# A change to a kernel

A Trainium2 kernel in raw Bass for eight cores. Each change is traced through the code before it is run; then its result is given, and at the end why.

## The inputs

From the reference program:

~~~python
kernel_name = 'mk_seq_postln_d2_jaxref_r8_5086c0'
~~~

The reference program's inputs, by name, type and shape, before any split over the cores:

~~~text
L0_attn_x: float32 [16, 256, 128]
L0_attn_log_A: float32 [128, 32]
L0_attn_B_w: float32 [32, 128]
L0_attn_B_b: float32 [32]
L0_attn_C_w: float32 [32, 128]
L0_attn_C_b: float32 [32]
L0_attn_D_skip: float32 [128]
L0_attn_dt_w: float32 [128, 128]
L0_attn_dt_b: float32 [128]
L0_ffn_w_freq_real: float32 [128, 128]
L0_ffn_w_freq_imag: float32 [128, 128]
L0_ffn_bias: float32 [128]
L1_attn_xk: float32 [4, 128, 128]
L1_attn_xv: float32 [4, 128, 128]
L1_attn_time_decay: float32 [128, 1]
L1_attn_time_first: float32 [128, 1]
L1_attn_time_mix_k: float32 [1, 1, 128]
L1_attn_time_mix_v: float32 [1, 1, 128]
L1_attn_time_mix_r: float32 [1, 1, 128]
L1_attn_Wk: float32 [128, 128]
L1_attn_Wv: float32 [128, 128]
L1_attn_Wr: float32 [128, 128]
L1_attn_Wo: float32 [128, 128]
L1_ffn_w_gate: float32 [352, 128]
L1_ffn_w_up: float32 [352, 128]
L1_ffn_w_down: float32 [128, 352]
~~~

## The kernel

This version passes the check below. Parts that the changes do not touch are left out, as marked.

~~~python
from contextlib import ExitStack
import numpy as np
import concourse.bass as bass
from concourse import mybir
F32 = mybir.dt.float32
BF16 = mybir.dt.bfloat16
I32 = mybir.dt.int32
ALU = mybir.AluOpType
ACT = mybir.ActivationFunctionType
AX = mybir.AxisListType
CORES = 8
P = 128
BATCH, SEQ = 16, 256
NSEQ = BATCH // CORES
T = NSEQ * SEQ
NT = T // P
TPS = SEQ // P
NST = 32
DL = P // NST
NG = P // DL
QD = P // 32
# ... lines 22 to 24 left out
QB = 16
WGU = 2 * NFT * P
WQN = WGU + FF
# ... lines 28 to 30 left out
X_STEPS = 9
LEAD = 3
HALF_DOWN = 1.0 - 2.0 ** -24
# ... lines 34 to 61 stand in the diff
TILES_TO = [s * TPS + t0 + n for s, t0, n in UNITS]
UNIT_OF = [u for u, (_, _, n) in enumerate(UNITS) for _ in range(n)]
# ... lines 64 to 70 stand in the diff
        def sem(name):
# ... lines 72 to 94 stand in the diff
        mfftC = sb("mfftC", [P, P])
        cb_rep = sb("cb_rep", [P, P])
        woc = sb("woc", [P, P])
# ... lines 98 to 103 left out
        wam = sb("wam", [P, WQN // QB])
        wsc = sb("wsc", [P, WQN // QB])
        wri = sb("wri", [P, WQN // QB])
        neg = sb("neg", [P, T])
# ... lines 108 to 116 stand in the diff
        hh = [sb(f"hh{i}", [P, T]) for i in range(NH)]
        pp = [sb(f"pp{i}", [P, T]) for i in range(NH)]
        def both(name, shape, dt=F32):
            return [sb(f"{name}{s}", shape, dt) for s in range(NSEQ)]
        yT = both("yT", [P, SEQ])
        squared = sb("squared", [P, 4, NSEQ, TPS, P])
# ... lines 123 to 157 left out
        hqT = tiles("hqT", [P, len(FCH) * P])
        ss4 = tiles("ss4", [P, 1])
        ve4 = tiles("ve4", [P, 1])
# ... lines 161 to 178 stand in the diff
        y_sb = sem("y_out"); l1_mm = sem("centred_product")
        sq1 = sem("norm1_squares"); rs1 = sem("norm1_rstd"); zc_ok = sem("fourier_rows")
        sq2 = sem("norm2_squares"); rs2 = sem("norm2_rstd"); x2_ok = sem("x2_rows")
        x2_tr = sem("x2_transposed"); x2T_ok = sem("x2_transposed_out")
        k_mm = sem("key_product"); v_mm = sem("value_product"); r_mm = sem("gate_product")
        k_min = sem("key_clamped"); kc_ok = sem("key_exp"); kce_ok = sem("key_first")
        kv_ok = sem("key_value"); kve_ok = sem("key_value_first"); sk_ok = sem("key_scan")
        skv_ok = sem("key_value_scan"); wk_ok = sem("denominator"); wkv_ok = sem("numerator")
        rec_ok = sem("denominator_inverse"); th_ok = sem("gate_tanh"); o1_ok = sem("gated_numerator")
        oT_ok = sem("time_mix"); z3_mm = sem("time_mix_rows")
        sq3 = sem("norm3_squares"); rs3 = sem("norm3_rstd"); x3_ok = sem("x3_rows")
        xq_v = sems("x_quant_vector"); xq_tr = sem("x_quant_transposed"); xqT_ok = sem("x_quant_out")
# ... lines 191 to 194 left out
        def blocks(a):
            return a.rearrange("p (b e) -> p b e", e=QB)
        def spread(s):
            return s.unsqueeze(2).to_broadcast([P, s.shape[1], QB])
        def seqs(a):
            return a.rearrange("p (s t) -> p s t", s=NSEQ)
        def tile(a, i):
            return a[:, i * P:(i + 1) * P]
        def cols(u):
            _, t0, n = UNITS[u]
            return slice(t0 * P, (t0 + n) * P)
# ... lines 206 to 231 stand in the diff
            sp.wait_ge(s_out, 16 * NT)
        @block.gpsimd
        def _(pool):
            nc.gpsimd.memset(nhalf[:, :], -0.5).then_inc(g_prep, 1)
            nc.gpsimd.memset(zeros[:, :], 0.0).then_inc(g_prep, 1)
            for s in range(NSEQ):
                nc.gpsimd.memset(x2T[s][:, 0:1], 0.0).then_inc(g_prep, 1)
                nc.gpsimd.memset(sk[s][:, 0:1], 0.0).then_inc(g_prep, 1)
# ... lines 240 to 257 stand in the diff
                nc.gpsimd.tensor_tensor(seqs(pp[i % NH][:, :]), seqs(hh[i % NH][:, :]), slots(crep, i),
                                        ALU.mult).then_inc(read_g, 1)
            def rsqrt(i, u, squares, done):
                s, t0, n = UNITS[u]
                w = slice(t0, t0 + n)
                pool.wait_ge(squares, TILES_TO[u])
                nc.gpsimd.tensor_scalar(ve[s][:, i, w], ss[s][:, i, w], 1.0 / P, LN_EPS, ALU.mult, ALU.add).then_inc(done, 1)
                pool.wait_ge(done, 2 * u + 1)
                nc.gpsimd.tensor_tensor(rstd[s][:, i, w], ve[s][:, i, w], nhalf[:, w], ALU.pow).then_inc(done, 1)
            def numerator(u):
# ... lines 268 to 270 left out
                nc.gpsimd.tensor_tensor(wkv[s][:, c], kve[s][:, c], skv[s][:, c], ALU.add).then_inc(wkv_ok, 1)
# ... lines 272 to 280 left out
            def requantise_h(t):
# ... lines 282 to 284 left out
                nc.gpsimd.tensor_tensor(blocks(hv[t][:, :]), blocks(hn[t][:, :]), spread(hsc[t][:, :]),
                                        ALU.mult).then_inc(h_g[t], 1)
            def back_on_scales(begin, end):
                c, b = slice(begin, end), slice(begin // QB, end // QB)
                pool.wait_ge(w_steps, 6)
                nc.gpsimd.tensor_tensor(wn[:, c], wn[:, c], wp[:, c], ALU.subtract).then_inc(w_pool, 1)
                pool.wait_ge(w_pool, 4 if begin else 2)
                nc.gpsimd.tensor_tensor(blocks(wq[:, c]), blocks(wn[:, c]), spread(wsc[:, b]), ALU.mult).then_inc(w_pool, 1)
            def rsqrt4(t):
                pool.wait_ge(sq4[t], 1)
                nc.gpsimd.tensor_scalar(ve4[t][:, :], ss4[t][:, :], 1.0 / P, LN_EPS, ALU.mult, ALU.add).then_inc(rs4_ok[t], 1)
                pool.wait_ge(rs4_ok[t], 1)
                nc.gpsimd.tensor_tensor(rs4[t][:, :], ve4[t][:, :], nhalf[:, 0:1], ALU.pow).then_inc(rs4_ok[t], 1)
            for i in range(NI):
# ... lines 299 to 304 stand in the diff
                    rsqrt(0, 0, sq1, rs1)
                if i == N0 + 6:
# ... lines 307 to 332 left out
        def _(act):
            def step(ins, name):
                prepared[name] = len(prepared) + 1
# ... lines 336 to 411 stand in the diff
                                              scale=cst[:, C_1MK + i:C_1MK + i + 1]), f'mix {2 * i + 1}')
            def gate_up_weights():
                for o, b, name, n in ((wgT, UP_BANK[0], 'wgT', 5), (wuT, G_BANK[0], 'wuT', 6)):
                    act.wait_ge(p_prep, n)
                    step(nc.scalar.activation(o[:, :], bank[b][:, 0:FF], ACT.Copy), name)
# ... lines 417 to 420 left out
            def y_out(u):
                s, c = UNITS[u][0], cols(u)
                act.wait_ge(red_ok, (B0, len(BATCHES))[s])
                nc.scalar.activation(yT[s][:, c], bank[Y_BANK[s]][:, c], ACT.Copy).then_inc(y_sb, 1)
# ... lines 425 to 445 left out
            def key(u):
# ... lines 447 to 450 left out
                nc.scalar.activation(kce[s][:, c], kc[s][:, c], ACT.Identity, bias=cst[:, C_EPS:C_EPS + 1],
                                     scale=cst[:, C_FIRST:C_FIRST + 1]).then_inc(kce_ok, 1)
# ... lines 453 to 465 left out
            def x3_rows(u):
                s = UNITS[u][0]
                act.wait_ge(rs3, 2 * u + 2)
                for k, t in enumerate(tiles_of(u)):
                    nc.scalar.activation(tile(x3[s][:, :], t), tile(bank[A_BANK[u]][:, :], k), ACT.Copy,
                                         scale=rstd[s][:, 2, t:t + 1]).then_inc(x3_ok, 1)
# ... lines 472 to 478 left out
            def h_out(t):
                act.wait_ge(h_tr[t], 1)
                nc.scalar.activation(hqT[t][:, 0:2 * P], bank[UP_BANK[t]][:, 0:2 * P], ACT.Copy).then_inc(hqT_ok[t], 1)
                nc.scalar.activation(hqT[t][0:96, 2 * P:3 * P], bank[UP_BANK[t]][0:96, 2 * P:3 * P], ACT.Copy).then_inc(hqT_ok[t], 1)
            def squares4(t):
                s, i = divmod(t, TPS)
# ... lines 485 to 487 left out
            def out_rows(t):
                act.wait_ge(rs4_ok[t], 2)
# ... lines 490 to 507 stand in the diff
                if i == N0 + 10:
                    x2_rows(0)
# ... lines 510 to 555 left out
            out_rows(2)
            out_rows(3)
# ... lines 558 to 588 stand in the diff
            def scan(i):
                dve.wait_ge(drive_ok, i + 1)
                dve.wait_ge(decay_ok, i + 1)
                if i >= NH:
                    dve.wait_ge(read_g, READ_COUNT[i - NH])
                nc.vector.tensor_tensor_scan(hh[i % NH][:, :], av[i % NB][:, :], bank[U_BANK[i % NU_BANK]][:, :], 0.0,
# ... lines 595 to 601 stand in the diff
                                        ALU.mult).then_inc(read_v, 1)
            def rounded_weights(step):
                if step == 0:
                    dve.wait_ge(w_pool, 1)
                    nc.vector.tensor_single_scalar(wp[:, :].bitcast(I32), wn[:, :].bitcast(I32), EXP_MASK,
                                                   ALU.bitwise_and).then_inc(w_steps, 1)
                if step == 1:
                    dve.wait_ge(w_steps, 4)
                    nc.vector.tensor_scalar(wp[:, :], wp[:, :], 1.0, MAGIC, ALU.max, ALU.mult).then_inc(w_steps, 1)
                if step == 2:
                    dve.wait_ge(w_steps, 5)
                    nc.vector.scalar_tensor_tensor(wn[:, :], wn[:, :], HALF_DOWN, wp[:, :], ALU.mult,
                                                   ALU.add).then_inc(w_steps, 1)
# ... lines 615 to 659 left out
            def quantise_x(u, begin, end):
                s, c = UNITS[u][0], cols(u)
                b = slice(c.start // QB, c.stop // QB)
                for step in range(begin, end):
# ... lines 664 to 667 left out
                    if step == 0:
                        ins = nc.vector.tensor_reduce(xam[s][:, b], blocks(x3[s][:, c]), AX.X, ALU.max,
                                                      apply_absolute_value=True)
# ... lines 671 to 688 left out
            def hidden(t, begin, end):
                for step in range(begin, end):
# ... lines 691 to 695 left out
                    if step == 1:
                        ins = nc.vector.tensor_reduce(ham[t][:, :], blocks(hv[t][:, :]), AX.X, ALU.max,
                                                      apply_absolute_value=True)
# ... lines 699 to 716 left out
            def regrid_h(t):
                dve.wait_ge(h_v[t], 7)
                nc.vector.tensor_tensor(hn[t][:, :], hn[t][:, :], hp[t][:, :], ALU.subtract).then_inc(h_g[t], 1)
            def rescale_h(t):
# ... lines 721 to 727 stand in the diff
            drive(1)
            for i in range(1, NI):
                if i + 1 < NI:
                    drive(i + 1)
# ... lines 732 to 737 stand in the diff
                        read(i)
                if i == N0 + 6:
# ... lines 740 to 786 left out
        def _(pe):
            def mm(o, lhsT, rhs, start=True, stop=True, **kw):
# ... lines 789 to 883 stand in the diff
                    mm(o[:, 2 * P:3 * P], mat[:, W_O, :], mat[:, W_CEN, :]).then_inc(p_prep, 1)
            def gate_up_transposes():
                pe.wait_ge(w_pool, 3)
                pe.wait_ge(x3_ok, TILES_TO[0])
                weights(bank[UP_BANK[0]], [(f, P, wq[0:n, j * P:(j + 1) * P], n) for j, (f, n) in enumerate(FCH)])
                weights(bank[G_BANK[0]], [(f, P, wq[0:n, (NFT + j) * P:(NFT + j + 1) * P], n) for j, (f, n) in enumerate(FCH)])
            def down_transposes():
                pe.wait_ge(w_pool, 5)
# ... lines 892 to 909 left out
            def product(i, o, u, done):
                s, c = UNITS[u][0], cols(u)
                mm(o, wmix[:, 2 * i, :], x2T[s][:, c.start + 1:c.stop + 1], True, False)
                mm(o, wmix[:, 2 * i + 1, :], x2T[s][:, c], False, True).then_inc(done, 1)
# ... lines 914 to 921 left out
            def gate_product(u):
                c = cols(u)
# ... lines 924 to 930 stand in the diff
                for k, t in enumerate(tiles_of(u)):
                    o = tile(bank[A_BANK[u]][:, :], k)
                    mm(o, x2T[s][:, 1 + t * P:1 + (t + 1) * P], mat[:, W_CEN, :], True, False)
# ... lines 934 to 943 left out
            def gate_up(t):
# ... lines 945 to 948 left out
                mm(bank[UP_BANK[t]][:, 0:FF], tile(xqT[s][:, :], i), wuT[:, :]).then_inc(gu_mm[t], 1)
# ... lines 950 to 954 left out
            def down(t):
# ... lines 956 to 958 left out
                mm(o, ident, tile(x3[s][:, :], i), True, False)
                pe.wait_ge(hqT_ok[t], 2)
                for j, (f, n) in enumerate(FCH):
# ... lines 962 to 984 stand in the diff
            keep_warm(4, Y_BANK[1])
            time_mix_rows(0)
            keep_warm(5, Y_BANK[1])
            x2_transpose(1)
            keep_warm(1, Y_BANK[1])
# ... lines 990 to 1022 left out
def constants():
    i = np.arange(P)
    ang = 2.0 * np.pi * ((i[:, None] * i[None, :]) % P) / P
    cos, sin = np.cos(ang), np.sin(ang)
    centre = np.eye(P) - 1.0 / P
# ... lines 1028 to 1038 stand in the diff
    log_a = a("L0_attn_log_A").reshape(QD, NG // QD, DL, NST).transpose(2, 3, 1, 0).reshape(P, NG)
    vecs = np.concatenate([col("L0_attn_dt_b"), rep("L0_attn_B_b"), rep("L0_attn_C_b"), col("L0_attn_D_skip"),
                           col("L1_attn_time_decay"), col("L1_attn_time_first"), col("L1_attn_time_mix_k"),
                           col("L1_attn_time_mix_v"), col("L1_attn_time_mix_r"), col("L0_ffn_bias"), log_a], axis=1)
    slots = {W_ID: ident, W_B: np.tile(a("L0_attn_B_w").T, (1, DL)),
             W_C: np.tile(a("L0_attn_C_w").T, (1, DL)), W_CEN: centre,
             W_FR: a("L0_ffn_w_freq_real"), W_FI: a("L0_ffn_w_freq_imag"), W_COS: cos, W_SIN: sin, W_NSIN: nsin,
             W_K: a("L1_attn_Wk").T, W_V: a("L1_attn_Wv").T, W_R: a("L1_attn_Wr").T, W_O: a("L1_attn_Wo")}
    mats = np.stack([slots[i] for i in range(NW)], axis=1)
    wq = np.zeros((P, WQN), np.float32)
    for i, n in enumerate(("L1_ffn_w_gate", "L1_ffn_w_up")):
# ... lines 1050 to 1068 stand in the diff
~~~

## The check

Each version is built for the chip and then run in the instruction-level simulator with its race detector on. The run must end, and the outputs must be finite and agree with the reference within bounds. A version can fail by a data race, a semaphore race, a deadlock, NaN or inf, wrong values, a read of memory that it has not written, or a refusal by the build. The simulator fills memory that was never written with NaN and refuses most reads of bytes that still belong to an earlier tile. The race detector takes semaphore waits and drains, with what follows from them, as order. Queue order serves between TensorE's matmuls and transposes, except in the row-tile case below; on another engine it does not order a compute instruction's write after an earlier compute instruction's read, whatever the distance. It also counts as data races, when nothing orders them, two engines on one PSUM bank and 32-partition quadrant, reads included; two matmuls from different row tiles of one tiling mode into one bank and quadrant; and two Pool instructions in which different Q7 cores both read or both write the same 16 partitions, the cores being counted from each operand's start partition. A wait on an engine's compute instruction covers its earlier compute instructions. Most reads of SBUF or PSUM bytes last written under another tensor's name are refused, padding included.

## Change 1, to the kernel above

~~~diff
--- before.py
+++ after.py
@@ -34,28 +34,27 @@
 MAGIC = 1.5 * 2.0 ** 22
 (V_DTB, V_BB, V_CB, V_D, V_DECAY, V_FIRST, V_MK, V_MV, V_MR, V_BIAS, V_LOGA) = range(11)
 NV = V_LOGA + NG
+F_DT, F_ID4 = NV, NV + P
+F_X = F_ID4 + 32
 (W_B, W_C, W_ID, W_FR, W_FI, W_COS, W_SIN, W_NSIN, W_K, W_V, W_R, W_O, W_CEN, W_G) = range(14)
 NW = W_CEN + 1
 (C_LAM0, C_FIRST, C_LAM, C_EPS, C_D1, C_1MK, C_1MV, C_1MR) = range(8)
-NF = 4
-NM = 8
+NGL = NG // QD
 NB, NH = 4, 8
-WHOLE = 8
-ITEMS = [[(g, 0), (g, 1)] for g in range(WHOLE)]
-ITEMS += [[(g, s), (g + 1, s)] for s in range(NSEQ) for g in range(WHOLE, NG, 2)]
+ITEMS = [(gl, q, s) for s in range(NSEQ) for gl in range(0, NGL, 2) for q in range(QD)]
 NI = len(ITEMS)
-N0 = NI - (NG - WHOLE) // 2
-BATCHES = [list(range(i, i + 4)) for i in range(0, WHOLE, 4)] + [[i, i + 1] for i in range(WHOLE, NI, 2)]
+N0 = NI // NSEQ
+BATCHES = [list(range(i, i + QD)) for i in range(0, NI, QD)]
 BATCH_OF = [b for b, items in enumerate(BATCHES) for _ in items]
 B0 = BATCH_OF[N0 - 1] + 1
 RED_LAG = 5
-VEC_READS = (3, 5, 7, 24, NI - 1)
+VEC_READS = (NI - 1,)
 READ_COUNT = [sum(j not in VEC_READS for j in range(i + 1)) for i in range(NI)]
 READ_COUNT_V = [sum(j in VEC_READS for j in range(i + 1)) for i in range(NI)]
 DT_BANK, U_BANK = (0, 1), (2, 3, 4)
 Y_BANK = (5, 6)
 NU_BANK = len(U_BANK)
-BC_BANK = (4, 7)
+Z_BANK, B_BC, C_BC = 1, 7, 4
 PREP_BANK = 7
 UNITS = [(0, 0, TPS)] + [(1, t, 1) for t in range(TPS)]
 NU = len(UNITS)
@@ -64,7 +63,7 @@
 A_BANK, B_BANK = (7, 0, 2), (4, 1, 3)
 V_BANK, V_COL = (Y_BANK[0], A_BANK[1], A_BANK[2]), (0, SEQ, SEQ)
 G_BANK, UP_BANK = (7, 4, 0, 2), (5, 6, 1, 3)
-def build(nc, first_in, mats, wq_in, pick_in, out):
+def build(nc, first_in, mats, wq_in, red_in, out):
     with ExitStack() as ctx:
         def sb(name, shape, dt=F32):
             return ctx.enter_context(nc.sbuf_tensor(name, shape, dt))
@@ -72,23 +71,20 @@
             return ctx.enter_context(nc.semaphore(name))
         def sems(name, n=NU):
             return [sem(f"{name}{i}") for i in range(n)]
-        first = sb("first", [P, T + NV + P])
-        xt, vec, w_dt = first[:, 0:T], first[:, T:T + NV], first[:, T + NV:]
+        first = sb("first", [P, F_X + T])
+        vec, w_dt, id4, xt = first[:, 0:NV], first[:, F_DT:F_DT + P], first[:, F_ID4:F_X], first[:, F_X:]
         mat = sb("mat", [P, NW + 1, P])
         ident = mat[:, W_ID, :]
         wq = sb("wq", [P, WQN])
-        pick = sb("pick", [P, 92])
-        id3, red = pick[0:96, 0:32], pick[:, 32:92]
-        idle = sb("idle", [P, SEQ], BF16)
+        red = sb("red", [P, 60])
+        idle = sb("idle", [P, T], BF16)
         cst = sb("cst", [P, 8])
         asc = sb("asc", [P, NG])
         zeros = sb("zeros", [P, SEQ])
         lam_row = sb("lam_row", [P, SEQ])
         nhalf = sb("nhalf", [P, TPS])
         diag = sb("diag", [P, P])
-        sel = sb("sel", [96, NG // QD, DL, NST], BF16)
-        selp = sb("selp", [P, (NM - NF) // QD, QD, DL, NST], BF16)
-        sel32 = sb("sel32", [P, NF // QD, QD, DL, NST])
+        sel = sb("sel", [P, NGL, DL, NST])
         biasb = sb("biasb", [P, P])
         pq = sb("pq", [P, 2, P])
         mfftT = sb("mfftT", [P, P])
@@ -108,9 +104,6 @@
         pos = sb("pos", [P, T])
         dtt = sb("dtt", [P, T])
         uu = sb("uu", [P, T])
-        rest = sb("rest", [P, 2, T])
-        part = sb("part", [P, 2, 3, T], BF16)
-        du3 = sb("du3", [96, 2, QD, T], BF16)
         brep = sb("brep", [P, T])
         crep = sb("crep", [P, T])
         av = [sb(f"av{i}", [P, T]) for i in range(NB)]
@@ -161,18 +154,15 @@
         rs4 = tiles("rs4", [P, 1])
         yo = tiles("yo", [P, P])
         bank = [ctx.enter_context(nc.psum_tensor(f"bank{i}", [P, T], F32)) for i in range(8)]
-        s_first = sem("x_vecs_dt_loaded"); s_bc = sem("bc_weights_identity_loaded")
-        s_sel = sem("selectors_loaded"); s_wq = sem("ffn_weights_loaded"); s_late = sem("late_mats_loaded")
+        s_first = sem("x0_vecs_dt_loaded"); s_bc = sem("bc_weights_loaded"); s_x1 = sem("x1_loaded")
+        s_id = sem("identity_loaded"); s_red = sem("reduction_loaded"); s_wq = sem("ffn_weights_loaded"); s_late = sem("late_mats_loaded")
         s_out = sem("out_stored")
         idle_ok = sem("idle_operand"); g_prep = sem("gpsimd_prep"); a_prep = sem("scalar_prep"); v_prep = sem("vector_prep")
         p_prep = sem("tensor_prep")
-        sel_ok = sem("selectors_gpsimd"); w_steps = sem("weight_quant_vector"); w_pool = sem("weight_quant_gpsimd")
-        dt_mm = sem("dt_product"); b_mm = sem("b_product"); c_mm = sem("c_product")
+        sel_v = sem("selectors_vector"); sel_g = sem("selectors_gpsimd"); w_steps = sem("weight_quant_vector"); w_pool = sem("weight_quant_gpsimd")
+        z_mm = sem("dt_product"); b_mm = sem("b_product"); c_mm = sem("c_product")
         sp_abs = sem("softplus_scalar"); sp_pos = sem("softplus_positive"); dt_ok = sem("dt_ready")
         u_ok = sem("u_ready"); b_ok = sem("b_ready"); c_ok = sem("c_ready")
-        hi_dt = sem("dt_parts_scalar"); hi_u = sem("u_parts_scalar")
-        lo_dt = sem("dt_parts_gpsimd"); lo_u = sem("u_parts_gpsimd")
-        moved = sem("parts_moved")
         dt_sp = sem("dt_spread"); u_sp = sem("u_spread"); decay_ok = sem("decay"); drive_ok = sem("drive")
         state_ok = sem("state"); read_g = sem("read_gpsimd"); read_v = sem("read_vector")
         red_ok = sem("batch_reduced")
@@ -206,26 +196,21 @@
         def tiles_of(u):
             _, t0, n = UNITS[u]
             return range(t0, t0 + n)
+        def seq_cols(s):
+            return slice(s * SEQ, (s + 1) * SEQ)
         def slots(a, i):
-            (_, s0), (_, s1) = ITEMS[i]
-            if s0 != s1:
-                return seqs(a[:, :])
-            return a[:, s0 * SEQ:(s0 + 1) * SEQ].unsqueeze(1).to_broadcast([P, 2, SEQ])
+            return a[:, seq_cols(ITEMS[i][2])].unsqueeze(1).to_broadcast([P, 2, SEQ])
         block = ctx.enter_context(nc.Block())
         prepared = {}
         @block.sync
         def _(sp):
-            sp.dma_start(first[:, :], first_in).then_inc(s_first, 16)
-            sp.dma_start(mat[:, W_B:W_ID + 1, :], mats[:, W_B:W_ID + 1, :]).then_inc(s_bc, 16)
+            sp.dma_start(first[:, 0:F_X + SEQ], first_in[:, 0:F_X + SEQ]).then_inc(s_first, 16)
+            sp.dma_start(mat[:, W_B:W_ID, :], mats[:, W_B:W_ID, :]).then_inc(s_bc, 16)
+            sp.dma_start(first[:, F_X + SEQ:], first_in[:, F_X + SEQ:]).then_inc(s_x1, 16)
+            sp.dma_start(ident, mats[:, W_ID, :]).then_inc(s_id, 16)
+            sp.dma_start(red[:, :], red_in).then_inc(s_red, 16)
             sp.dma_start(wq[:, :], wq_in).then_inc(s_wq, 16)
-            sp.dma_start(pick[:, :], pick_in).then_inc(s_sel, 16)
             sp.dma_start(mat[:, W_FR:NW, :], mats[:, W_FR:NW, :]).then_inc(s_late, 16)
-            for j, (done, u_done) in enumerate(((hi_dt, hi_u), (hi_dt, hi_u), (lo_dt, lo_u))):
-                sp.wait_ge(done, min(j + 1, 2))
-                sp.wait_ge(u_done, min(j + 1, 2))
-                for q in range(QD):
-                    sp.dma_start(du3[32 * j:32 * j + 32, :, q, :],
-                                 part[32 * q:32 * q + 32, :, j, :]).then_inc(moved, 16)
             for t in range(NT):
                 sp.wait_ge(yo_ok[t], 1)
                 sp.dma_start(out[t * P:(t + 1) * P, :], yo[t][:, :]).then_inc(s_out, 16)
@@ -240,18 +225,21 @@
                 nc.gpsimd.memset(skv[s][:, 0:1], 0.0).then_inc(g_prep, 1)
             for a in av:
                 nc.gpsimd.memset(seqs(a[:, :])[:, :, 0:1], 0.0).then_inc(g_prep, 1)
-            pool.wait_ge(s_sel, 16)
-            nc.gpsimd.tensor_scalar(sel[:, :, :, :], id3[:, :].rearrange("p (g d) -> p g d", d=DL).unsqueeze(3)
-                                    .to_broadcast([96, NG // QD, DL, NST]), 1.0, None, ALU.mult).then_inc(sel_ok, 1)
-            for k, (whole, hi, lo) in enumerate(((dtt, hi_dt, lo_dt), (uu, hi_u, lo_u))):
-                pool.wait_ge(hi, 1)
-                nc.gpsimd.tensor_tensor(rest[:, k, :], whole[:, :], part[:, k, 0, :], ALU.subtract).then_inc(lo, 1)
-            for k, (hi, lo) in enumerate(((hi_dt, lo_dt), (hi_u, lo_u))):
-                pool.wait_ge(hi, 2)
-                pool.wait_ge(lo, 1)
-                nc.gpsimd.tensor_tensor(part[:, k, 2, :], rest[:, k, :], part[:, k, 1, :], ALU.subtract).then_inc(lo, 1)
+            pool.wait_ge(s_first, 16)
+            nc.gpsimd.tensor_copy(sel[:, 2:, :, :], id4[:, 2 * DL:].rearrange("p (g d) -> p g d", d=DL).unsqueeze(3)
+                                  .to_broadcast([P, NGL - 2, DL, NST])).then_inc(sel_g, 1)
             pool.wait_ge(c_ok, 1)
+            def second_dt_u():
+                c = seq_cols(1)
+                pool.wait_ge(sp_pos, 2)
+                pool.wait_ge(sp_abs, 6)
+                nc.gpsimd.tensor_tensor(dtt[:, c], pos[:, c], neg[:, c], ALU.add).then_inc(dt_ok, 1)
+                pool.wait_ge(dt_ok, 2)
+                pool.wait_ge(s_x1, 16)
+                nc.gpsimd.tensor_tensor(uu[:, c], dtt[:, c], xt[:, c], ALU.mult).then_inc(u_ok, 1)
             def read(i):
+                if i == N0:
+                    pool.wait_ge(c_ok, 2)
                 pool.wait_ge(state_ok, i + 1)
                 if i >= NH:
                     pool.wait_ge(red_ok, BATCH_OF[i - NH] + 1)
@@ -299,6 +287,8 @@
                 if i not in VEC_READS:
                     read(i)
                 if i == 6:
+                    second_dt_u()
+                if i == 8:
                     pool.wait_ge(w_steps, 3)
                     nc.gpsimd.tensor_tensor(blocks(wn[:, :]), blocks(wq[:, :]), spread(wri[:, :]), ALU.mult).then_inc(w_pool, 1)
                 if i == N0 + 4:
@@ -336,76 +326,77 @@
                 ins.then_inc(a_prep, 1)
             nc.scalar.preload_act_table_set("natural_log_exp_and_others")
             act.wait_ge(s_first, 16)
-            step(nc.scalar.activation(cst[:, C_LAM0:C_LAM0 + 1], vec[:, V_DECAY:V_DECAY + 1], ACT.Exp), 'decay')
-            step(nc.scalar.activation(cst[:, C_FIRST:C_FIRST + 1], vec[:, V_FIRST:V_FIRST + 1], ACT.Exp), 'first')
             step(nc.scalar.activation(asc[:, :], vec[:, V_LOGA:V_LOGA + NG], ACT.Exp), 'minus A')
-            step(nc.scalar.activation(cst[:, C_D1:C_D1 + 1], vec[:, V_D:V_D + 1], ACT.Identity, bias=1.0), 'd plus 1')
-            step(nc.scalar.activation(cst[:, C_1MK:C_1MR + 1], vec[:, V_MK:V_MR + 1], ACT.Identity, scale=-1.0, bias=1.0), '1 - mix')
+            def softplus(s):
+                c = seq_cols(s)
+                z = bank[PREP_BANK if s else Z_BANK][:, 0:SEQ]
+                act.wait_ge(z_mm, s + 1)
+                nc.scalar.activation(neg[:, c], z, ACT.Abs, bias=vec[:, V_DTB:V_DTB + 1]).then_inc(sp_abs, 1)
+                act.wait_ge(sp_abs, 3 * s + 1)
+                nc.scalar.activation(neg[:, c], neg[:, c], ACT.Exp, scale=-1.0).then_inc(sp_abs, 1)
+                act.wait_ge(sp_abs, 3 * s + 2)
+                nc.scalar.activation(neg[:, c], neg[:, c], ACT.Ln, bias=1.0).then_inc(sp_abs, 1)
+            softplus(0)
             act.wait_ge(a_prep, prepared['minus A'])
             step(nc.scalar.activation(asc[:, :], asc[:, :], ACT.Copy, scale=-1.0), 'A')
-            act.wait_ge(dt_mm, 1)
-            nc.scalar.activation(neg[:, :], bank[DT_BANK[0]][:, :], ACT.Abs, bias=vec[:, V_DTB:V_DTB + 1]).then_inc(sp_abs, 1)
-            act.wait_ge(sp_abs, 1)
-            nc.scalar.activation(neg[:, :], neg[:, :], ACT.Exp, scale=-1.0).then_inc(sp_abs, 1)
-            act.wait_ge(sp_abs, 2)
-            nc.scalar.activation(neg[:, :], neg[:, :], ACT.Ln, bias=1.0).then_inc(sp_abs, 1)
-            act.wait_ge(b_mm, 1)
-            nc.scalar.activation(brep[:, :], bank[BC_BANK[0]][:, :], ACT.Identity,
-                                 bias=vec[:, V_BB:V_BB + 1]).then_inc(b_ok, 1)
-            act.wait_ge(c_mm, 1)
-            nc.scalar.activation(crep[:, :], bank[BC_BANK[1]][:, :], ACT.Identity,
-                                 bias=vec[:, V_CB:V_CB + 1]).then_inc(c_ok, 1)
-            act.wait_ge(s_bc, 16)
-            act.wait_ge(a_prep, prepared['d plus 1'])
-            step(nc.scalar.activation(diag[:, :], ident, ACT.Copy, scale=cst[:, C_D1:C_D1 + 1]), 'diag')
+            act.wait_ge(a_prep, prepared['A'])
             def decay(i):
                 act.wait_ge(dt_sp, i + 1)
                 if i >= NB:
                     act.wait_ge(state_ok, i - NB + 1)
-                (g0, s0), (g1, s1) = ITEMS[i]
+                gl, q, _ = ITEMS[i]
                 a, dt = seqs(av[i % NB][:, :]), seqs(bank[DT_BANK[i % 2]][:, :])
-                if g0 == g1:
-                    ins = nc.scalar.activation(a[:, :, 1:SEQ], dt[:, :, 1:SEQ], ACT.Exp, scale=asc[:, g0:g0 + 1])
-                else:
-                    nc.scalar.activation(a[:, 0, 1:SEQ], dt[:, 0, 1:SEQ], ACT.Exp, scale=asc[:, g0:g0 + 1])
-                    ins = nc.scalar.activation(a[:, 1, 1:SEQ], dt[:, 1, 1:SEQ], ACT.Exp, scale=asc[:, g1:g1 + 1])
+                for k in range(2):
+                    g = (gl + k) * QD + q
+                    ins = nc.scalar.activation(a[:, k, 1:SEQ], dt[:, k, 1:SEQ], ACT.Exp, scale=asc[:, g:g + 1])
                 ins.then_inc(decay_ok, 1)
-            def split_high():
-                act.wait_ge(dt_ok, 1)
-                nc.scalar.activation(part[:, 0, 0, :], dtt[:, :], ACT.Copy).then_inc(hi_dt, 1)
-                act.wait_ge(u_ok, 1)
-                nc.scalar.activation(part[:, 1, 0, :], uu[:, :], ACT.Copy).then_inc(hi_u, 1)
-            def split_middle_dt():
-                act.wait_ge(lo_dt, 1)
-                nc.scalar.activation(part[:, 0, 1, :], rest[:, 0, :], ACT.Copy).then_inc(hi_dt, 1)
-            def split_middle_u():
-                act.wait_ge(lo_u, 1)
-                nc.scalar.activation(part[:, 1, 1, :], rest[:, 1, :], ACT.Copy).then_inc(hi_u, 1)
+            def second_b_c():
+                c = seq_cols(1)
+                act.wait_ge(c_mm, 2)
+                nc.scalar.activation(brep[:, c], bank[PREP_BANK][:, 0:SEQ], ACT.Identity,
+                                     bias=vec[:, V_BB:V_BB + 1]).then_inc(b_ok, 1)
+                nc.scalar.activation(crep[:, c], bank[PREP_BANK][:, SEQ:T], ACT.Identity,
+                                     bias=vec[:, V_CB:V_CB + 1]).then_inc(c_ok, 1)
             def prep(g):
+                if g == 1:
+                    step(nc.scalar.activation(cst[:, C_D1:C_D1 + 1], vec[:, V_D:V_D + 1], ACT.Identity, bias=1.0), 'd plus 1')
+                    act.wait_ge(s_id, 16)
+                    act.wait_ge(a_prep, prepared['d plus 1'])
+                    step(nc.scalar.activation(diag[:, :], ident, ACT.Copy, scale=cst[:, C_D1:C_D1 + 1]), 'diag')
+                if g == 2:
+                    step(nc.scalar.activation(cst[:, C_LAM0:C_LAM0 + 1], vec[:, V_DECAY:V_DECAY + 1], ACT.Exp), 'decay')
+                    step(nc.scalar.activation(cst[:, C_FIRST:C_FIRST + 1], vec[:, V_FIRST:V_FIRST + 1], ACT.Exp), 'first')
+                    step(nc.scalar.activation(cst[:, C_1MK:C_1MR + 1], vec[:, V_MK:V_MR + 1], ACT.Identity, scale=-1.0, bias=1.0), '1 - mix')
                 if g == 4:
-                    act.wait_ge(a_prep, prepared['A'])
+                    softplus(1)
+                if g == 7:
+                    second_b_c()
+                if g == 8:
+                    act.wait_ge(a_prep, prepared['decay'])
                     step(nc.scalar.activation(cst[:, C_LAM:C_LAM + 1], cst[:, C_LAM0:C_LAM0 + 1], ACT.Exp, scale=-1.0), 'lam')
                     act.wait_ge(a_prep, prepared['lam'])
                     step(nc.scalar.activation(lam_row[:, :], zeros[:, :], ACT.Identity, bias=cst[:, C_LAM:C_LAM + 1]), 'lam row')
                     step(nc.scalar.activation(cst[:, C_EPS:C_EPS + 1], zeros[:, 0:1], ACT.Copy, bias=K_EPS), 'eps')
                     step(nc.scalar.activation(biasb[:, :], zeros[:, 0:P], ACT.Identity, bias=vec[:, V_BIAS:V_BIAS + 1]), 'bias')
-                if g == 9:
+                if g == 11:
                     act.wait_ge(p_prep, 1)
                     step(nc.scalar.activation(pq[:, :, :], bank[PREP_BANK][:, 0:2 * P].rearrange("p (a b) -> p a b", b=P),
                                               ACT.Copy, scale=1.0 / P), 'pq')
-                if g == 11:
+                if g == 13:
                     act.wait_ge(p_prep, 2)
                     step(nc.scalar.activation(mfftT[:, :], bank[PREP_BANK][:, 0:P], ACT.Copy), 'mfftT')
-                if g == 13:
+                if g == 15:
                     act.wait_ge(p_prep, 3)
                     step(nc.scalar.activation(mfftC[:, :], bank[PREP_BANK][:, 0:P], ACT.Copy), 'mfftC')
-                if g == 15:
+                if g == 17:
                     act.wait_ge(p_prep, 4)
                     step(nc.scalar.activation(mat[:, W_G, :], bank[PREP_BANK][:, 0:P], ACT.Copy), 'G')
                     step(nc.scalar.activation(cb_rep[:, :], bank[PREP_BANK][:, P:2 * P], ACT.Copy), 'cb')
                     step(nc.scalar.activation(woc[:, :], bank[PREP_BANK][:, 2 * P:3 * P], ACT.Copy, scale=0.5), 'woc')
                 if 9 <= g < 12:
                     i = g - 9
+                    if i == 0:
+                        act.wait_ge(s_late, 16)
                     step(nc.scalar.activation(wmix[:, 2 * i, :], mat[:, W_K + i, :], ACT.Copy,
                                               scale=vec[:, V_MK + i:V_MK + i + 1]), f'mix {2 * i}')
                     step(nc.scalar.activation(wmix[:, 2 * i + 1, :], mat[:, W_K + i, :], ACT.Copy,
@@ -490,18 +481,12 @@
                 nc.scalar.activation(yo[t][:, :], bank[G_BANK[t]][:, 0:P], ACT.Copy, scale=rs4[t][:, :]).then_inc(yo_ok[t], 1)
             for i in range(NI):
                 decay(i)
-                if i == 0:
-                    split_high()
-                if i == 1:
-                    split_middle_dt()
-                if i == 2:
-                    split_middle_u()
                 if i == N0 - 2:
                     nc.scalar.preload_act_table_set("exp_and_others")
                 prep(i)
-                if i == N0 + 4:
+                if i == N0 + 5:
                     y_out(0)
-                if i == N0 + 5:
+                if i == N0 + 6:
                     squares1(0)
                 if i == N0 + 9:
                     squares2(0)
@@ -558,31 +543,45 @@
         @block.vector
         def _(dve):
             nc.vector.memset(idle[:, :], 0.0).then_inc(idle_ok, 1)
-            dve.wait_ge(s_bc, 16)
-            for gl in range(NF // QD):
-                nc.vector.tensor_copy(sel32[:, gl, :, :, :], ident.rearrange("p (q d) -> p q d", q=QD)[:, :, DL * gl:DL * gl + DL]
-                                      .unsqueeze(3).to_broadcast([P, QD, DL, NST])).then_inc(v_prep, 1)
-            dve.wait_ge(s_wq, 16)
-            nc.vector.tensor_reduce(wam[:, :], blocks(wq[:, :]), AX.X, ALU.max,
-                                    apply_absolute_value=True).then_inc(w_steps, 1)
             dve.wait_ge(s_first, 16)
-            dve.wait_ge(sp_abs, 1)
-            nc.vector.tensor_scalar(pos[:, :], bank[DT_BANK[0]][:, :], vec[:, V_DTB:V_DTB + 1], 0.0,
-                                    ALU.add, ALU.max).then_inc(sp_pos, 1)
-            dve.wait_ge(sp_pos, 1)
-            dve.wait_ge(sp_abs, 3)
-            nc.vector.tensor_tensor(dtt[:, :], pos[:, :], neg[:, :], ALU.add).then_inc(dt_ok, 1)
-            dve.wait_ge(dt_ok, 1)
-            nc.vector.tensor_tensor(uu[:, :], dtt[:, :], xt[:, :], ALU.mult).then_inc(u_ok, 1)
-            dve.wait_ge(w_steps, 1)
-            nc.vector.tensor_scalar(wsc[:, :], wam[:, :], 1.0 / 6.0, 1e-12, ALU.mult, ALU.max).then_inc(w_steps, 1)
-            for gl in range((NM - NF) // QD):
-                nc.vector.tensor_copy(selp[:, gl, :, :, :], ident.rearrange("p (q d) -> p q d", q=QD)
-                                      [:, :, NF + DL * gl:NF + DL * gl + DL]
-                                      .unsqueeze(3).to_broadcast([P, QD, DL, NST])).then_inc(v_prep, 1)
-            dve.wait_ge(w_steps, 2)
-            nc.vector.reciprocal(wri[:, :], wsc[:, :]).then_inc(w_steps, 1)
+            nc.vector.tensor_copy(sel[:, 0:2, :, :], id4[:, 0:2 * DL].rearrange("p (g d) -> p g d", d=DL).unsqueeze(3)
+                                  .to_broadcast([P, 2, DL, NST])).then_inc(sel_v, 1)
+            def positive(s):
+                c = seq_cols(s)
+                dve.wait_ge(sp_abs, 3 * s + 1)
+                nc.vector.tensor_scalar(pos[:, c], bank[PREP_BANK if s else Z_BANK][:, 0:SEQ], vec[:, V_DTB:V_DTB + 1], 0.0,
+                                        ALU.add, ALU.max).then_inc(sp_pos, 1)
+            def first_b_c():
+                c = seq_cols(0)
+                dve.wait_ge(b_mm, 1)
+                nc.vector.tensor_scalar(brep[:, c], bank[B_BC][:, 0:SEQ], vec[:, V_BB:V_BB + 1], None,
+                                        ALU.add).then_inc(b_ok, 1)
+                dve.wait_ge(c_mm, 1)
+                nc.vector.tensor_scalar(crep[:, c], bank[C_BC][:, 0:SEQ], vec[:, V_CB:V_CB + 1], None,
+                                        ALU.add).then_inc(c_ok, 1)
+            def first_dt_u():
+                c = seq_cols(0)
+                dve.wait_ge(sp_pos, 1)
+                dve.wait_ge(sp_abs, 3)
+                nc.vector.tensor_tensor(dtt[:, c], pos[:, c], neg[:, c], ALU.add).then_inc(dt_ok, 1)
+                dve.wait_ge(dt_ok, 1)
+                nc.vector.tensor_tensor(uu[:, c], dtt[:, c], xt[:, c], ALU.mult).then_inc(u_ok, 1)
+            def weight_scales():
+                dve.wait_ge(s_wq, 16)
+                nc.vector.tensor_reduce(wam[:, :], blocks(wq[:, :]), AX.X, ALU.max,
+                                        apply_absolute_value=True).then_inc(w_steps, 1)
+                dve.wait_ge(w_steps, 1)
+                nc.vector.tensor_scalar(wsc[:, :], wam[:, :], 1.0 / 6.0, 1e-12, ALU.mult, ALU.max).then_inc(w_steps, 1)
+                dve.wait_ge(w_steps, 2)
+                nc.vector.reciprocal(wri[:, :], wsc[:, :]).then_inc(w_steps, 1)
+            positive(0)
+            first_b_c()
+            first_dt_u()
             def drive(i):
+                if i == 0:
+                    dve.wait_ge(b_ok, 1)
+                if i == N0:
+                    dve.wait_ge(b_ok, 2)
                 dve.wait_ge(u_sp, i + 1)
                 driven = seqs(bank[U_BANK[i % NU_BANK]][:, :])
                 nc.vector.tensor_tensor(driven, driven, slots(brep, i), ALU.mult).then_inc(drive_ok, 1)
@@ -595,7 +594,7 @@
                                              ALU.mult, ALU.add).then_inc(state_ok, 1)
             def read(i):
                 dve.wait_ge(state_ok, i + 1)
-                dve.wait_ge(c_ok, 1)
+                dve.wait_ge(c_ok, 1 if i < N0 else 2)
                 if i >= NH:
                     dve.wait_ge(red_ok, BATCH_OF[i - NH] + 1)
                 nc.vector.tensor_tensor(seqs(pp[i % NH][:, :]), seqs(hh[i % NH][:, :]), slots(crep, i),
@@ -721,7 +720,6 @@
                 dve.wait_ge(h_g[t], 2)
                 nc.vector.tensor_tensor(blocks(hv[t][:, :]), blocks(hn[t][:, :]), spread(hsc[t][:, :]),
                                         ALU.mult).then_inc(h_g[t], 1)
-            dve.wait_ge(b_ok, 1)
             dve.wait_ge(g_prep, 2 + 3 * NSEQ + NB)
             drive(0)
             scan(0)
@@ -732,6 +730,10 @@
                 scan(i)
                 if i - 1 in VEC_READS:
                     read(i - 1)
+                if i == 4:
+                    weight_scales()
+                if i == 5:
+                    positive(1)
                 if i == NI - 1:
                     clamp(0)
                     if i in VEC_READS:
@@ -789,95 +791,102 @@
                 return nc.tensor.matmul(o, lhsT, rhs, start=start, stop=stop, **kw)
             pe.wait_ge(idle_ok, 1)
             for _ in range(11):
-                mm(bank[Y_BANK[0]][:, 0:SEQ], idle[:, 0:P], idle[:, :])
+                mm(bank[Y_BANK[0]][:, 0:SEQ], idle[:, 0:P], idle[:, 0:SEQ])
             pe.wait_ge(s_first, 16)
-            mm(bank[DT_BANK[0]][:, :], w_dt, xt[:, :]).then_inc(dt_mm, 1)
+            mm(bank[Z_BANK][:, 0:SEQ], w_dt, xt[:, seq_cols(0)]).then_inc(z_mm, 1)
             pe.wait_ge(s_bc, 16)
-            mm(bank[BC_BANK[0]][:, :], mat[:, W_B, :], xt[:, :]).then_inc(b_mm, 1)
-            mm(bank[BC_BANK[1]][:, :], mat[:, W_C, :], xt[:, :]).then_inc(c_mm, 1)
-            def spread_to(o, i, src, each, parts):
-                (g0, s0), (g1, s1) = ITEMS[i]
-                if g0 == g1:
-                    gl, q = divmod(g0, QD)
-                    if g0 < NF:
-                        return mm(o[:, :], sel32[32*q:32*q+32, gl, q, :, :].rearrange("p d n -> p (d n)"), src[32*q:32*q+32, :])
-                    if g0 < NM:
-                        for j in range(3):
-                            ins = mm(o[:, :], selp[:, gl - NF // QD, q, :, :].rearrange("p d n -> p (d n)"), each[:, j, :],
-                                     j == 0, j == 2)
-                        return ins
-                    return mm(o[:, :], sel[:, gl, :, :].rearrange("p d n -> p (d n)"), parts[:, q, :])
-                for k, (g, s) in enumerate(ITEMS[i]):
-                    gl, q = divmod(g, QD)
-                    ins = mm(o[:, k * SEQ:(k + 1) * SEQ], sel[:, gl, :, :].rearrange("p d n -> p (d n)"),
-                             parts[:, q, s * SEQ:(s + 1) * SEQ])
-                return ins
+            mm(bank[B_BC][:, 0:SEQ], mat[:, W_B, :], xt[:, seq_cols(0)]).then_inc(b_mm, 1)
+            mm(bank[C_BC][:, 0:SEQ], mat[:, W_C, :], xt[:, seq_cols(0)]).then_inc(c_mm, 1)
+            def spread_to(o, src, i, k):
+                gl, q, s = ITEMS[i]
+                rows = slice(32 * q, 32 * q + 32)
+                return mm(o[:, k * SEQ:(k + 1) * SEQ], sel[rows, gl + k, :, :].rearrange("p d n -> p (d n)"),
+                          src[rows, seq_cols(s)])
+            def spread_dt(i, k):
+                if k == 0:
+                    if i % N0 == 0:
+                        pe.wait_ge(dt_ok, 1 + i // N0)
+                    if i == 1:
+                        pe.wait_ge(sp_pos, 1)
+                    if i == QD:
+                        pe.wait_ge(sel_g, 1)
+                    if i >= 2:
+                        pe.wait_ge(decay_ok, i - 1)
+                ins = spread_to(bank[DT_BANK[i % 2]], dtt, i, k)
+                if k == 1:
+                    ins.then_inc(dt_sp, 1)
+            def spread_u(i, k):
+                if k == 0:
+                    if i % N0 == 0:
+                        pe.wait_ge(u_ok, 1 + i // N0)
+                    if i == U_BANK.index(C_BC):
+                        pe.wait_ge(c_ok, 1)
+                    if i >= NU_BANK:
+                        pe.wait_ge(state_ok, i - NU_BANK + 1)
+                ins = spread_to(bank[U_BANK[i % NU_BANK]], uu, i, k)
+                if k == 1:
+                    ins.then_inc(u_sp, 1)
             def spread_item(i):
-                if i == 0:
-                    pe.wait_ge(dt_ok, 1)
-                    pe.wait_ge(v_prep, NF // QD)
-                if i == 1:
-                    pe.wait_ge(sp_pos, 1)
-                if i == NF:
-                    for done in (hi_dt, hi_u, lo_dt, lo_u):
-                        pe.wait_ge(done, 2)
-                    pe.wait_ge(v_prep, NF // QD + (NM - NF) // QD)
-                if i == NM:
-                    pe.wait_ge(moved, 16 * 3 * QD)
-                    pe.wait_ge(sel_ok, 1)
-                if i >= 2:
-                    pe.wait_ge(decay_ok, i - 1)
-                spread_to(bank[DT_BANK[i % 2]], i, dtt, part[:, 0, :, :], du3[:, 0, :, :]).then_inc(dt_sp, 1)
-                if i == 0:
-                    pe.wait_ge(u_ok, 1)
-                if i == NU_BANK - 1:
-                    pe.wait_ge(b_ok, 1)
-                if i >= NU_BANK:
-                    pe.wait_ge(state_ok, i - NU_BANK + 1)
-                if i >= N0 + 2:
-                    keep_warm(2, U_BANK[i % NU_BANK])
-                spread_to(bank[U_BANK[i % NU_BANK]], i, uu, part[:, 1, :, :], du3[:, 1, :, :]).then_inc(u_sp, 1)
+                for k in range(2):
+                    spread_u(i, k)
+                    if i + 1 < NI:
+                        spread_dt(i + 1, k)
             def skip():
                 pe.wait_ge(a_prep, prepared['diag'])
+                pe.wait_ge(s_x1, 16)
                 for s in range(NSEQ):
                     mm(bank[Y_BANK[s]][:, 0:SEQ], diag[:, :], xt[:, s * SEQ:(s + 1) * SEQ], True, False,
                        skip_group_check=True)
-            def reduce_batch(b):
+            def reduce_batch(b, k):
                 last = BATCHES[b][-1]
-                pe.wait_ge(read_g, READ_COUNT[last])
-                if READ_COUNT_V[last]:
-                    pe.wait_ge(read_v, READ_COUNT_V[last])
-                for s in range(NSEQ):
-                    for i in BATCHES[b]:
-                        for k, (g, si) in enumerate(ITEMS[i]):
-                            if si == s:
-                                gl, q = divmod(g, QD)
-                                ins = mm(bank[Y_BANK[s]][32 * q:32 * q + 32, 0:SEQ], red[:, 28 - 4 * gl:60 - 4 * gl],
-                                         pp[i % NH][:, k * SEQ:(k + 1) * SEQ], False, gl == NG // QD - 1,
-                                         skip_group_check=True)
-                ins.then_inc(red_ok, 1)
+                if b == 0 and k == 0:
+                    pe.wait_ge(s_red, 16)
+                if k == 0:
+                    pe.wait_ge(read_g, READ_COUNT[last])
+                    if READ_COUNT_V[last]:
+                        pe.wait_ge(read_v, READ_COUNT_V[last])
+                for i in BATCHES[b]:
+                    gl, q, s = ITEMS[i]
+                    ins = mm(bank[Y_BANK[s]][32 * q:32 * q + 32, 0:SEQ], red[:, 28 - 4 * (gl + k):60 - 4 * (gl + k)],
+                             pp[i % NH][:, k * SEQ:(k + 1) * SEQ], False, gl + k == NGL - 1, skip_group_check=True)
+                if k == 1:
+                    ins.then_inc(red_ok, 1)
+            def second_dt():
+                pe.wait_ge(s_x1, 16)
+                pe.wait_ge(b_ok, 1)
+                mm(bank[PREP_BANK][:, 0:SEQ], w_dt, xt[:, seq_cols(1)]).then_inc(z_mm, 1)
+            def second_b_c():
+                pe.wait_ge(sp_abs, 4)
+                pe.wait_ge(sp_pos, 2)
+                mm(bank[PREP_BANK][:, 0:SEQ], mat[:, W_B, :], xt[:, seq_cols(1)]).then_inc(b_mm, 1)
+                mm(bank[PREP_BANK][:, SEQ:T], mat[:, W_C, :], xt[:, seq_cols(1)]).then_inc(c_mm, 1)
             def weights(o, parts, by=ident):
                 for at, n, src, m in parts:
                     ins = mm(o[0:n, at:at + m], src, by[0:m, 0:m])
                 ins.then_inc(p_prep, 1)
             def prep(g):
                 o = bank[PREP_BANK]
-                if g == 8:
+                if g == 3:
+                    second_dt()
+                if g == 6:
+                    second_b_c()
+                if g == 10:
                     pe.wait_ge(s_late, 16)
-                    pe.wait_ge(c_ok, 1)
+                    pe.wait_ge(s_id, 16)
+                    pe.wait_ge(c_ok, 2)
                     mm(o[:, 0:P], mat[:, W_FR, :], mat[:, W_COS, :], True, False)
                     mm(o[:, 0:P], mat[:, W_FI, :], mat[:, W_SIN, :], False, True)
                     mm(o[:, P:2 * P], mat[:, W_FI, :], mat[:, W_COS, :], True, False)
                     mm(o[:, P:2 * P], mat[:, W_FR, :], mat[:, W_NSIN, :], False, True).then_inc(p_prep, 1)
-                if g == 10:
+                if g == 12:
                     pe.wait_ge(a_prep, prepared['pq'])
                     mm(o[:, 0:P], mat[:, W_COS, :], pq[:, 0, :], True, False)
                     mm(o[:, 0:P], mat[:, W_NSIN, :], pq[:, 1, :], False, False)
                     mm(o[:, 0:P], ident, ident, False, True).then_inc(p_prep, 1)
-                if g == 12:
+                if g == 14:
                     pe.wait_ge(a_prep, prepared['mfftT'])
                     mm(o[:, 0:P], mfftT[:, :], mat[:, W_CEN, :]).then_inc(p_prep, 1)
-                if g == 14:
+                if g == 16:
                     pe.wait_ge(a_prep, prepared['mfftC'])
                     mm(o[:, 0:P], mat[:, W_CEN, :], mfftC[:, :])
                     mm(o[:, P:2 * P], biasb[:, :], mat[:, W_CEN, :])
@@ -924,7 +933,7 @@
                 product(2, bank[B_BANK[u]][:, 0:c.stop - c.start], u, r_mm)
             def keep_warm(n, b):
                 for _ in range(n):
-                    mm(bank[b][:, :], sel[:, 0, :, :].rearrange("p d n -> p (d n)"), du3[:, 0, 0, :])
+                    mm(bank[b][:, :], idle[:, 0:P], idle[:, :])
             def time_mix_rows(u):
                 s = UNITS[u][0]
                 pe.wait_ge(kv_ok, u + 1)
@@ -962,23 +971,25 @@
                     ins = mm(o, hqT[t][0:n, j * P:(j + 1) * P], wdT[0:n, j, :], False, j == len(FCH) - 1)
                 ins.then_inc(z4_mm[t], 1)
             summed = 0
+            pe.wait_ge(sel_v, 1)
+            for k in range(2):
+                spread_dt(0, k)
             for i in range(NI):
                 spread_item(i)
                 if i == 3:
                     skip()
                 prep(i)
-                if i == N0 + 2:
+                while summed < 2 * len(BATCHES) and BATCHES[summed // 2][-1] + RED_LAG + summed % 2 <= i:
+                    reduce_batch(summed // 2, summed % 2)
+                    summed += 1
+                if i == N0 + 6:
                     pe.wait_ge(a_prep, prepared['woc'])
-                while summed < len(BATCHES) and BATCHES[summed][-1] + RED_LAG <= i:
-                    reduce_batch(summed)
-                    summed += 1
-                if i == N0 + 5:
                     centred(0)
             x2_transpose(0)
             key_product(0)
             value_product(0)
-            for b in range(summed, len(BATCHES)):
-                reduce_batch(b)
+            for b in range(summed, 2 * len(BATCHES)):
+                reduce_batch(b // 2, b % 2)
             gate_product(0)
             centred(1)
             centred(2)
@@ -1028,11 +1039,11 @@
     red = np.zeros((DL, NST, 60), np.float32)
     for dl in range(DL):
         red[dl, :, 28 + dl] = 1.0
-    id3 = np.tile(np.eye(32, dtype=np.float32), (3, 1))
+    id4 = np.tile(np.eye(32, dtype=np.float32), (QD, 1))
     f = lambda a: a.astype(np.float32)
-    return f(np.eye(P)), f(centre), f(cos), f(sin), f(-sin), id3, red.reshape(P, 60)
+    return f(np.eye(P)), f(centre), f(cos), f(sin), f(-sin), id4, red.reshape(P, 60)
 def layout(v):
-    ident, centre, cos, sin, nsin, id3, red = constants()
+    ident, centre, cos, sin, nsin, id4, red = constants()
     a = lambda n: np.asarray(v[n])
     col = lambda n: a(n).reshape(-1, 1)
     rep = lambda n: np.tile(a(n).reshape(-1, 1), (DL, 1))
@@ -1050,19 +1061,17 @@
         for j, (f, m) in enumerate(FCH):
             wq[0:m, (i * NFT + j) * P:(i * NFT + j + 1) * P] = a(n)[f:f + m]
     wq[:, WGU:] = a("L1_ffn_w_down")
-    pick = np.zeros((P, 92), np.float32)
-    pick[0:96, 0:32], pick[:, 32:] = id3, red
-    return {"mats": mats, "wq": wq, "pick": pick}, np.concatenate([vecs, a("L0_attn_dt_w").T], axis=1)
+    return {"mats": mats, "wq": wq, "red": red}, np.concatenate([vecs, a("L0_attn_dt_w").T, id4], axis=1)
 def kernel(**inputs):
     import concourse.bacc as bacc
     from concourse.bass_utils import run_bass_kernel_spmd
     nc = bacc.Bacc("TRN2", target_bir_lowering=False, num_devices=CORES)
     x = np.asarray(inputs["L0_attn_x"]).reshape(CORES, T, P)
     shared, vecs_dt = layout(inputs)
-    maps = [{"in_" + n: np.ascontiguousarray(v) for n, v in dict(shared, first=np.concatenate([x[c].T, vecs_dt], axis=1)).items()}
+    maps = [{"in_" + n: np.ascontiguousarray(v) for n, v in dict(shared, first=np.concatenate([vecs_dt, x[c].T], axis=1)).items()}
             for c in range(CORES)]
     ins = {n: nc.dram_tensor(n, v.shape, mybir.dt.from_np(v.dtype), kind="ExternalInput").ap() for n, v in maps[0].items()}
     out = nc.dram_tensor("out_rows", (T, P), F32, kind="ExternalOutput").ap()
-    build(nc, ins["in_first"], ins["in_mats"], ins["in_wq"], ins["in_pick"], out)
+    build(nc, ins["in_first"], ins["in_mats"], ins["in_wq"], ins["in_red"], out)
     r = run_bass_kernel_spmd(nc, maps, core_ids=list(range(CORES)))
     return np.concatenate([r.results[c]["out_rows"] for c in range(CORES)]).reshape(BATCH, SEQ, P)
~~~

### Trace

1. Hunks in order.
- Constants: `ITEMS` becomes (gl, q, s) triples, `BATCHES` groups of four, `VEC_READS` only NI-1; banks `Z_BANK, B_BC, C_BC = 1, 7, 4`.
- Buffers: `first` is reordered, `red` replaces `pick`, `sel` becomes fp32, `idle` grows to T; `rest`, `part`, `du3`, `sel32`, `selp` go.
- Semaphores: `s_x1`, `s_id`, `s_red`, `sel_v`, `sel_g`, `z_mm` are new.
- Sync: split loads, no part moves.
- Pool: partial `sel`, `second_dt_u`, item 8 weight work.
- ScalarE: per-sequence softplus, shifted `prep`, `y_out(0)` and `squares1(0)` one item later relative to N0.
- VectorE: first-half b, c, dt, u; later `weight_scales` and `positive(1)`.
- TensorE: row-tiled spreads one item ahead, half-batch reductions, moved `centred(0)`.
- Host: matching layout and argument names.

2. Numbers. DL=4, NG=32, QD=4, so NGL=8. ITEMS has 2·4·4=32 entries, N0=16. There are 8 batches and B0=4. NV=42, F_DT=42, F_ID4=170, F_X=202; `first` is 714 columns. The host concatenates 42+128+32, then 512. The layouts agree.

3. Are the values right? `sel[p,gl,d,n]` is id4 column 4gl+d, one where p mod 32 equals it. The product on rows 32q picks channel 32q+4gl+d. The decay uses `g = (gl + k) * QD + q`, and `log_a` is transposed to (DL,NST,NGL,QD), so its column is gl·QD+q. The reduction goes to rows 32q with `28 - 4 * (gl + k)`. All agree. `slots` broadcasts one sequence over the two groups, which matches both halves having the same s.

4. Is every selector written first? VectorE writes gl 0 and 1 after `s_first`; `pe.wait_ge(sel_v, 1)` precedes `spread_dt(0)`. Items 0 to 3 use gl 0 and 1 only. Item 4 uses 2 and 3, and `if i == QD: pe.wait_ge(sel_g, 1)` covers Pool's part. `spread_u(4)` comes later on the same queue.

5. Row tiles. Item i sits on row tile q=i%4, so bank 0 sees different tiles at items 0 and 2. Does queue order alone separate them? No: `spread_dt(i)` waits `decay_ok` i-1, so decay i-2 has finished, and that waited on the `dt_sp` of its matmuls. The U bank waits `state_ok` i-2, so scan i-3 has read it. The two k halves of one item share a tile. The second `start=True` clears bits in the bank, not data (the Trainium skill's PSUM page). Interleaved `spread_u(i)` and `spread_dt(i+1)` use different banks.

6. Bank first uses. Bank 1: z is read by ScalarE Abs, then VectorE after `sp_abs` 1; `spread_dt(1)` waits `sp_pos` 1, which covers both readers. Bank 4: `spread_u(2)` waits `c_ok` 1. Bank 7: `second_dt` waits `b_ok` 1; Abs(1) gives `sp_abs` 4, on which VectorE waits before reading; `second_b_c` waits `sp_abs` 4 and `sp_pos` 2; ScalarE reads b and c after `c_mm` 2; `prep(10)` waits `c_ok` 2. No two engines overlap.

7. Shared counters. `dt_ok` is raised by VectorE, then Pool. Pool waits `sp_pos` 2, from `positive(1)`, issued after `first_dt_u`; a wait on that covers the earlier instruction. `u_ok` follows the same way. `b_ok` and `c_ok` go VectorE, then ScalarE: ScalarE waits `c_mm` 2, and TensorE reaches that after its own waits on `b_ok` 1 and `c_ok` 1. Could a wait for 1 be met by the second increment? No, the increments are ordered.

8. Second-half start. PE item 3 runs `spread_u(3)` (`state_ok` 1) and `spread_dt(4)` (`decay_ok` 3), then `skip()` on diag from ScalarE g=1, then `second_dt`. ScalarE g=4 softplus needs only `z_mm` 2. VectorE item 5 needs `u_sp` 7 for drive(6); PE item 6 gives it before `prep(6)`, needing `state_ok` 4 and `decay_ok` 6, and decay(5) follows softplus(1). Then scan(5), `positive(1)`, and PE `second_b_c` can go. ScalarE g=7 waits on that and decay(7) needed only `dt_sp` 8 from PE item 6. No cycle. Pool's `second_dt_u` after read(6) feeds `dt_ok` 2, needed at PE item 15.

9. Reductions. Batch b, half k, fires at i=4b+8+k: batch 0 at 8 and 9, batch 3 at 20 and 21. Pool read(8) needs `red_ok` 1, from PE item 9; that needs `state_ok` 7 and `decay_ok` 9, neither dependent on read(8). scan(i) waits on read i-8. `red_ok` comes with k=1, after the k=0 matmuls, so `pp` reuse is safe. Batch 7 waits `read_g` 31 and `read_v` 1. `s_red` is waited on before the first use. Batches 6 and 7 fall after the loop; key and value products go first, so VectorE's `clamp(0)` before read(31) can proceed.

10. The sequence-0 tail. Batch 3 ends at PE 21, `y_out(0)` at ScalarE 21 waits `red_ok` 4, centred(0) is at PE 22, `squares1(0)` at ScalarE 22. Pool blocks at item 20 in `rsqrt(0, 0, sq1, rs1)` until then. Does that starve PE 22? It needs `state_ok` 20 and `decay_ok` 22; the next batch, at PE 24, needs `read_g` 20 only (items 16 to 19), and scans to 28 need reads only through 20. So Pool's stall closes. VectorE and Pool work at N0+6=22 is left out; if it is the next norm stage it has the same slack.

11. ScalarE prep. 'A' is waited on before any decay. 'first' and '1 - mix' at g=2 precede the wait on 'lam' at g=8, which covers the mixes at 9. `s_late` is waited on there. `prep` pairs are PE 10/12/14/16 with ScalarE 11/13/15/17; centred(0) waits 'woc' from 17. The zeros memset reaches ScalarE by `state_ok`, VectorE having waited `g_prep` 12 (2+6+4). Both softplus calls use Ln before the table switch at item 14.

12. Loads and removed waits. Second-half x has `s_x1` waits in `skip`, `second_dt` and Pool; `ident` has `s_id` for diag and `prep(10)`, and later TensorE users follow in its queue. `keep_warm` now reads `idle`, fully written before `idle_ok`. `v_prep` loses both visible increments and both visible waits.

13. Weight quantisation. Pool's product moves from item 6 to 8. It waits `w_steps` 3, given at VectorE item 4. Where `rounded_weights(0)` is called is left out; the printed part of the VectorE loop has none before item N0+6, so the wait on `w_pool` 1 appears to come later.

14. Memory shrinks by the dropped part buffers. New operands are ordinary: Pool touches only SBUF, and the VectorE adds have one PSUM input.

15. No fault stands. The riskiest access is the reuse of DT banks by different row tiles, closed by `pe.wait_ge(decay_ok, i - 1)`; next is bank 7's reuse, closed by `pe.wait_ge(b_ok, 1)`, `pe.wait_ge(sp_pos, 2)` and `pe.wait_ge(c_ok, 2)`. The forecast is a pass, with the left-out loop placements as the remaining risk.

Verdict before the run: it passes the check (chance of passing: 83 in 100).

### Result

The version passed the check. It also gave the right result on a Trainium2 chip.

## Why change 1 passed

A near version failed with a data race:

~~~text
RaceCondition: Single-core race (core 0)
READ(mat) without proper synchronization with prior op WRITE(mat) that updates late_mats_loaded to 16, but this READ only waited on late_mats_loaded >= 0. The prior op is SDMA packets on HWDGE queue of SP (qSPDynamicHW) engines 0,1,2,3,4,5,6,7,8,9,10,11,12,13,14,15 (#6 on engine 0).
Prior Instruction I-58 :  SP DMACopy out=[dt.float32@mat_set+384:[[1792, 128], [1, 1280]]] in=[dt.float32@in_mats_set+384:[[1664, 128], [1, 1280]]] queue=qSPDynamicHW mode=Copy oob_is_err=True cce_op=AluOpType.bypass single_packet=False ant_dge_precooked=True  update:S[late_mats_loaded]+=16
[cut]
~~~

From that version to this one:

~~~diff
--- before.py
+++ after.py
@@ -396,4 +396,6 @@
                 if 9 <= g < 12:
                     i = g - 9
+                    if i == 0:
+                        act.wait_ge(s_late, 16)
                     step(nc.scalar.activation(wmix[:, 2 * i, :], mat[:, W_K + i, :], ACT.Copy,
                                               scale=vec[:, V_MK + i:V_MK + i + 1]), f'mix {2 * i}')
~~~

The easiest break was ScalarE's read of `mat` in `mix 0` to `mix 3`; at item 11 the block with `act.wait_ge(p_prep, 1)` stands before `mix 4` and `mix 5` and covers them. The six mix activations read slots `W_K + i`, 8 to 10. The late DMA writes `W_FR:NW`, slots 3 to 12; the message's offset 384 is 3·128 and its 1280 is 10·128.

Before the change, ScalarE's `g == 9` block ran first and did `act.wait_ge(p_prep, 1)`. TensorE raises that only after `pe.wait_ge(s_late, 16)` in its `g == 8` block, so the load was ordered indirectly. Change 1 moves that TensorE block to 10 and the ScalarE wait to 11, while the mixes stay at 9 to 11. The added `act.wait_ge(s_late, 16)` at `i == 0` therefore carries the order, and covers the two later items on the same engine.

The near version lacks exactly those two lines. Its message says a READ of `mat` waited on `late_mats_loaded >= 0` after the DMA that writes that range. The shown part does not name the reader; as only these two lines differ and TensorE waits on `s_late` itself, it is one of `mix 0` to `mix 3`. The rule is the check's, that semaphore waits and drains, with what follows from them, give order. The Trainium skill's page "DMA: Bandwidth & Descriptors" agrees for DMA: only the full 16 means that all the data has landed.

The trace in hindsight. Step 11 decided it with "`s_late` is waited on there", though it did not say that the old cover through `p_prep` 1 had moved from item 9 to 11.

Step 8 is false in "decay(7) needed only `dt_sp` 8": it also waits `state_ok` 4 (7 - 4 + 1). That comes from scan(3), before VectorE's item 5, so no cycle follows. Its "softplus needs only `z_mm` 2" is also false: the same function waits `sp_abs` 4 and 5, both raised by ScalarE itself.

Steps 10 and 13 leaned on left-out lines: the item N0+6 work and the place of `rounded_weights(0)`. The pass settles both doubts for the simulator, and the chip gave the right result.

To carry over. When blocks of a preparation sequence are shifted to other loop items, check each read that stays behind for a DMA wait it had only indirectly, through another engine's semaphore in a block that moved.
